# A change to a kernel

A Trainium2 kernel in raw Bass. Each change is traced through the code before it is run; then its result is given, and at the end why.

## The inputs

From the reference program:

~~~python
kernel_name = 'mk_gnn_preln_d2_gnn_r8_5d7da8'
~~~

The reference program's inputs, by name, type and shape:

~~~text
x: float32 [6250, 512]
src: int32 [100000]
dst: int32 [100000]
edge_attr_4: float32 [100000, 4]
edge_attr_8: float32 [100000, 8]
L0_gnn_W0: float32 [512, 512]
L0_gnn_b0: float32 [512]
L0_gnn_lw0: float32 [512, 512]
L0_gnn_lb0: float32 [512]
L0_gnn_g0: float32 [512]
L0_gnn_be0: float32 [512]
L0_gnn_W1: float32 [512, 512]
L0_gnn_b1: float32 [512]
L0_gnn_lw1: float32 [512, 512]
L0_gnn_lb1: float32 [512]
L0_gnn_g1: float32 [512]
L0_gnn_be1: float32 [512]
L0_gnn_pw: float32 [512, 512]
L0_gnn_pb: float32 [512]
L1_gnn_W_up0: float32 [128, 128]
L1_gnn_W_up1: float32 [128, 128]
L1_gnn_W_mlp1: float32 [8, 64]
L1_gnn_W_mlp2: float32 [64, 64]
L1_gnn_W_mlp3: float32 [64, 64]
L1_gnn_W_mlp4: float32 [64, 512]
L1_gnn_W_out0: float32 [256, 128]
L1_gnn_W_out1: float32 [256, 128]
~~~

## The kernel

This version passes the check below. Parts that the changes do not touch are left out, as marked.

~~~python
from contextlib import ExitStack
import concourse.bass as bass
from concourse import mybir
P = 128
N, D, E = 6250, 512, 100000
NW = (N + P - 1) // P
NPAD = NW * P
TAIL = N - (NW - 1) * P
NT = 784
NG = NT // 2
NB = 8
NF = 4
NU = 4
KC = D // P
HID = 64
RB = 8
# ... lines 17 to 23 left out
F16 = mybir.dt.float16
I32 = mybir.dt.int32
X = mybir.AxisListType.X
def build(nc, a, out):
    with ExitStack() as ctx:
        def sb(name, shape, dt=F32):
            return ctx.enter_context(nc.sbuf_tensor(name, shape, dt))
        def sem(name):
# ... lines 32 to 38 stand in the diff
        up_d = dram("up_d", (NPAD, D))
        ext_d = dram("ext_d", (2, NG))
        rng_d = dram("rng_d", (NW, 2), I32)
        bank = [ctx.enter_context(nc.psum_tensor(f"bank{i}", [P, D], F32)) for i in range(8)]
        src_i = sb("src_i", [P, NT], I32)
        dst_f = sb("dst_f", [P, NT])
        y_t = sb("y_t", [P, NT * 4])
        ident = sb("ident", [P, P])
# ... lines 47 to 50 left out
        rdeg = sb("rdeg", [P, NW])
        dinv = sb("dinv", [P, NW])
        dinv2 = sb("dinv2", [P, NW])
        rng = sb("rng", [1, 2 * NW], I32)
# ... lines 55 to 61 stand in the diff
        w1 = sb("w1", [2 * RB, P])
# ... lines 63 to 68 stand in the diff
        ring_h = ring[:, :].bitcast(F16).rearrange("p (b k n) -> p b k n", b=NB, k=2)
        ring_u = ring[:, 0:NU * 2 * D].rearrange("p (b k n) -> p b k n", b=NU, k=2)
        early = [ring[:, i * NT:(i + 1) * NT] for i in range(5)]
        dst_i, hi_i, lo_i = (t.bitcast(I32) for t in early[0:3])
        hi_f, lo_f = early[3:5]
        dst_g = ring[0:NG // 4, 5 * NT:5 * NT + 1024].bitcast(I32)
# ... lines 75 to 85 stand in the diff
        rcol_i = sb("rcol_i", [NW, 2], I32)
        iota_i = sb("iota_i", [P, P], I32)
        pid_i = sb("pid_i", [P, 1], I32)
        pid = sb("pid", [P, 1])
        ef = sb("ef", [2 * RB, 2, D])
# ... lines 91 to 96 stand in the diff
        t32 = sb("t32", [P, 2, D])
        tout = sb("tout", [P, 2, 2 * D], F16)
        st = sb("st", [P, 2, 6])
        mv = sb("mv", [P, 2, 8])
        ohp = sb("ohp", [P, NB, 2, P], F16)
# ... lines 102 to 109 left out
        AT = sb("AT", [P, 8, P])
# ... lines 111 to 113 left out
        xs = sb("xs", [P, D])
        xT = sb("xT", [P, KC, P])
        xw = sb("xw", [P, D])
# ... lines 117 to 124 stand in the diff
        q2 = hB[:, 0, 0:256].rearrange("p (k n) -> p k n", k=2)
        q0 = hB[:, 1, :].rearrange("p (b k n) -> p b k n", b=2, k=2)
        mA, mB, mT = agg, hw, AT
        def s(name):
            return sem(name)
        s_edge, s_small, s_big = s("edges_in"), s("small_weights_in"), s("big_weights_in")
        s_gext, s_extst, s_extld, s_rst, s_rld = (s("ext_ready"), s("ext_stored"), s("ext_loaded"),
                                                  s("ranges_stored"), s("ranges_loaded"))
        s_cst, s_wz, s_wsc, s_rcol = s("constants_ready"), s("weights_zeroed"), s("weights_scaled"), s("ranges_ready")
        ef_in = [s(f"ef_in{i}") for i in range(2)]
# ... lines 135 to 140 stand in the diff
        t_st = [s(f"table0_stored{i}") for i in range(2)]
        n_st1, n_sd1, n_rs1, n_h, n_st2, n_sd2, n_rs2, n_t, n_out = (
            s("norm_stats1"), s("norm_std1"), s("norm_scale1"), s("norm_relu"), s("norm_stats2"),
            s("norm_std2"), s("norm_scale2"), s("norm_table_scaled"), s("norm_table_ready"))
        n_g, n_t32, n_hi = s("norm_times_g"), s("norm_table_f32"), s("norm_table_high")
        def peeled(eng, stages):
            depth = max(d for d, _ in stages)
            for w in range(depth + 1):
                for d, f in stages:
                    if w - d >= 0:
                        f(w - d)
            with eng.Fori(depth + 1, NW) as w:
                for d, f in stages:
                    f(w - d)
            for w in range(NW, NW + depth):
                for d, f in stages:
                    if w - d < NW:
                        f(w - d)
        def after(eng, sm, w, per=1):
            if isinstance(w, int):
                if w > 0:
                    eng.wait_ge(sm, w * per)
            else:
                eng.wait_ge(sm, w * per)
# ... lines 165 to 172 left out
        def window_range(eng, w):
            at = w * 2
# ... lines 175 to 191 left out
            with eng.Fori(2, NW - 1) as w:
                window(w)
            window(NW - 1)
# ... lines 195 to 204 stand in the diff
        G = [gcn_sems(0), gcn_sems(1)]
        w_bank = [[bank[2], bank[3]], [bank[7], bank[5]]]
        m_bank = [bank[4], bank[6]]
        M = {k: s("tp_" + k) for k in (
            "idx_ready", "w_done", "w13", "t2", "q0", "p2", "u_used", "w_read", "onehot", "seg_done",
            "sum_done", "mA", "mB", "turned", "mT_a", "mT_b", "o_done", "x1_in", "out_ready", "stored")}
# ... lines 211 to 213 left out
        def _(sp):
# ... lines 215 to 220 left out
            sp.dma_start(wo[:, 0:2, :], a["W_out0"].rearrange("(c p) n -> p c n", p=P)).then_inc(s_small, 16)
            sp.dma_start(wo[:, 2:4, :], a["W_out1"].rearrange("(c p) n -> p c n", p=P)).then_inc(s_small, 16)
            sp.wait_ge(s_wz, 3)
            for t, k, n in ((w1, "W_mlp1", RB), (w2, "W_mlp2", HID), (w3, "W_mlp3", HID)):
                for h in range(2):
                    sp.dma_start(t[h * n:(h + 1) * n, h * HID:(h + 1) * HID], a[k]).then_inc(s_small, 16)
            for h in range(2):
                for c, f in enumerate((0, 2, 1, 3)):
                    sp.dma_start(w4[h * HID:(h + 1) * HID, c * P:(c + 1) * P],
# ... lines 230 to 243 stand in the diff
                        sp.wait_ge(n_h, j * 2 - 1 + b)
                    sp.dma_start(xin[:, b, :], a["x"][bass.ds((j * 2 + b) * P, P), :]).then_inc(x_in[b], 16)
            def store_table(j):
                for b in range(2):
                    sp.wait_ge(n_out, j * 2 + 1 + b)
                    sp.dma_start(tab_d[0][bass.ds((j * 2 + b) * P, P), :], tout[:, b, :]).then_inc(t_st[b], 16)
# ... lines 250 to 254 left out
            sp.dma_start(xin[0:TAIL, 0, :], a["x"][N - TAIL:N, :]).then_inc(x_in[0], 16)
            store_table(NW // 2 - 1)
            sp.wait_ge(n_out, NW)
            sp.dma_start(tab_d[0][(NW - 1) * P:, :], tout[:, 0, :]).then_inc(t_st[0], 16)
            sp.wait_ge(t_st[0], 16 * (NW // 2 + 1))
            sp.wait_ge(t_st[1], 16 * (NW // 2))
            for L in range(2):
# ... lines 262 to 265 left out
                def store_r(w, S=S):
                    sp.wait_ge(S["relu_done"], w + 1)
                    sp.dma_start(rows(r0_d, w), r[:, :]).then_inc(S["r_stored"], 16)
                def store_tab(w, S=S):
# ... lines 270 to 280 left out
                def store_x1(w, S=S):
                    sp.wait_ge(S["x1_ready"], w + 1)
                    sp.dma_start(rows(x1_d, w), x1[:, :]).then_inc(S["x1_stored"], 16)
                def store_up(w, S=S):
                    sp.wait_ge(S["up_ready"], w + 1)
                    sp.dma_start(rows(up_d, w), uo[:, :]).then_inc(S["up_stored"], 16)
                c = sp.alloc_register(f"sp_gcn{L}_count")
                sp.reg_mov(c, 1)
                def relay(w, S=S, c=c):
                    lo, hi = window_range(sp, w)
                    with sp.Fori(lo, hi) as g:
                        n = sp.snap(c)
                        def arrived(b):
                            sp.wait_ge(S["got"][b], sp.snap((n + (NF - 1)) // NF * 32))
                            sp.nop().then_inc(S["arrived"], 1)
                            sp.reg_add(c, c, 1)
                        pick(sp, sp.snap(n % NF), 0, NF, arrived)
                def load_ef(j):
                    for b in range(2):
                        if not isinstance(j, int) or j > 0:
                            sp.wait_ge(m1, j * 2 - 1 + b)
# ... lines 302 to 320 stand in the diff
                lo, hi = window_range(sp, w)
                with sp.Fori(lo, hi) as g:
                    n = sp.snap(c)
                    def load(b):
                        sp.wait_ge(M["w_done"], n)
                        sp.reg_add(c, c, 1)
                        sp.dma_start(hid[:, b, :], hid_d[bass.ds(g, 1), :, :].rearrange("g p e -> p (g e)")).then_inc(
                            M["hid_in"][b], 16)
                    pick(sp, sp.snap(n % 2), 0, 2, load)
            def load_x1(w):
                after(sp, M["out_ready"], w)
                sp.dma_start(xw[:, :], rows(x1_d, w)).then_inc(M["x1_in"], 16)
            def store_out(w):
                sp.wait_ge(M["out_ready"], w + 1)
                if isinstance(w, int) and w == NW - 1:
                    sp.dma_start(out[N - TAIL:N, :], x1[0:TAIL, :]).then_inc(M["stored"], 16)
                else:
                    sp.dma_start(rows(out, w), x1[:, :]).then_inc(M["stored"], 16)
            peeled(sp, [(0, hidden), (2, store_out), (1, load_x1)])
            sp.wait_ge(M["stored"], 16 * NW)
        @block.gpsimd
        def _(g_):
            g_.iota(iota_i[:, :], [[1, P]], base=0, channel_multiplier=0).then_inc(s_cst, 1)
            g_.iota(pid_i[:, :], [[1, 1]], base=0, channel_multiplier=1).then_inc(s_cst, 1)
            g_.iota(asc_i[:, :], [[1, NG]], base=1, channel_multiplier=0).then_inc(s_cst, 1)
# ... lines 346 to 351 stand in the diff
            def norm_tiles(j, bs):
                for b in bs:
                    g_.wait_ge(n_t, j * 2 + 1 + b)
                    g_.tensor_tensor(tn[:, b, :], tn[:, b, :], bia["g0"][:, :], ALU.mult).then_inc(n_g, 1)
                for b in bs:
                    g_.wait_ge(n_hi, j * 2 + 1 + b)
                    g_.tensor_tensor(tout[:, b, D:], t32[:, b, :], tout[:, b, 0:D], ALU.subtract).then_inc(n_out, 1)
            looped(g_, lambda j: norm_tiles(j, (0, 1)), NW // 2)
            norm_tiles(NW // 2, (0,))
            def gathers(S, table, name, buffers, ring_v, idx_t, idx_by_pool):
# ... lines 362 to 365 left out
                def body(w):
                    lo, hi = window_range(g_, w)
                    with g_.Fori(lo, hi) as g:
                        n = g_.snap(c)
                        if idx_by_pool:
                            g_.wait_ge(S["u_used"], n)
# ... lines 372 to 376 left out
                        def gather(b):
# ... lines 378 to 381 left out
                            for k in range(2):
                                g_.indirect_dma_start(ring_v[:, b, k, :], None, table,
                                                      bass.IndirectOffsetOnAxis(idx_t[:, b, k:k + 1], 0)).then_inc(S["got"][b % len(S["got"])], 16)
                        pick(g_, g_.snap(n % buffers), 0, buffers, gather)
                peeled(g_, [(0, body)])
            g_.wait_ge(s_edge, 64)
            g_.wait_ge(s_rld, 16)
            g_.wait_ge(t_st[0], 16 * (NW // 2 + 1))
            g_.wait_ge(t_st[1], 16 * (NW // 2))
            gathers(G[0], tab_d[0], "gcn0", NB, ring_h, idx, False)
            g_.wait_ge(G[0]["tab_stored"], 16 * NW)
            gathers(G[1], tab_d[1], "gcn1", NB, ring_h, idx, False)
            g_.wait_ge(G[1]["up_stored"], 16 * NW)
            gathers(M, up_d, "tp", NU, ring_u, idx, True)
        @block.scalar
        def _(ac):
            ac.wait_ge(s_small, 16 * (len(bia) + 4 + 6 + 8))
            ac.mul(w1[:, :], w1[:, :], RB ** -0.5)
            for t in (w2, w3):
                ac.mul(t[:, :], t[:, :], SILU_2MOM * HID ** -0.5)
            ac.mul(w4[:, 0:3 * P], w4[:, 0:3 * P], SILU_2MOM * HID ** -0.5)
            ac.mul(w4[:, 3 * P:], w4[:, 3 * P:], SILU_2MOM * HID ** -0.5 * 3 ** -0.5)
            ac.mul(wup[:, :, :], wup[:, :, :], P ** -0.5)
# ... lines 405 to 412 stand in the diff
                    ac.activation(mv[:, b, 2:3], mv[:, b, 1:2], ACT.Sqrt, bias=eps[:, 0:1]).then_inc(n_sd1, 1)
                for b in bs:
                    ac.wait_ge(n_rs1, base + 1 + b)
                    ac.activation(hrel[:, b, :], xin[:, b, :], ACT.Relu, bias=mv[:, b, 4:5],
                                  scale=mv[:, b, 3:4]).then_inc(n_h, 1)
# ... lines 418 to 420 left out
                for b in bs:
                    ac.wait_ge(n_rs2, base + 1 + b)
                    ac.activation(tn[:, b, :], hrel[:, b, :], ACT.Identity, bias=mv[:, b, 4:5],
                                  scale=mv[:, b, 3:4]).then_inc(n_t, 1)
                for b in bs:
                    ac.wait_ge(n_t32, base + 1 + b)
                    after(ac, t_st[b], j, 16)
                    ac.copy(tout[:, b, 0:D], t32[:, b, :]).then_inc(n_hi, 1)
# ... lines 429 to 431 left out
            for L in range(2):
# ... lines 433 to 441 left out
                def copy_at(w, S=S):
# ... lines 443 to 452 left out
                def std(w, S=S):
                    ac.wait_ge(S["stats"], w + 1)
                    ac.activation(mv[:, 0, 2:3], mv[:, 0, 1:2], ACT.Sqrt, bias=eps[:, 0:1]).then_inc(S["std"], 1)
                def scaled(w, S=S):
                    ac.wait_ge(S["scale"], w + 1)
                    ac.activation(tn[:, 0, :], r[:, :], ACT.Identity, bias=mv[:, 0, 4:5],
                                  scale=mv[:, 0, 3:4]).then_inc(S["tn"], 1)
                def high(w, S=S):
# ... lines 461 to 467 left out
                def relu_h(w, S=S):
                    ac.wait_ge(S["scale"], w + 1)
                    after(ac, S["h_turned"], w)
                    ac.activation(hrel[:, 0, :], x1[:, :], ACT.Relu, bias=mv[:, 0, 4:5],
                                  scale=mv[:, 0, 3:4]).then_inc(S["h_ready"], 1)
                def copy_hT(w, S=S):
                    ac.wait_ge(S["h_turned"], w + 1)
                    after(ac, S["up_done"], w)
                    ac.copy(hT[:, :, :], bank[6][:, :].rearrange("p (c n) -> p c n", c=4)).then_inc(S["hT_ready"], 1)
                def up_out(w, S=S):
                    ac.wait_ge(S["up_done"], w + 1)
                    after(ac, S["up_stored"], w, 16)
                    ac.copy(uo[:, :], bank[7][:, :]).then_inc(S["up_ready"], 1)
# ... lines 481 to 486 left out
                def act2(j):
                    for b in range(2):
                        ac.wait_ge(m2, j * 2 + 1 + b)
                        if not isinstance(j, int) or j > 0:
                            ac.wait_ge(m3, j * 2 - 1 + b)
# ... lines 492 to 500 stand in the diff
                else:
                    peeled(ac, [(1, self_high), (2, copy_at), (4, copy_xT), (6, copy_hT), (7, up_out), (3, relu_r), (5, std),
                                (5, relu_h), (0, aggregate)])
# ... lines 504 to 510 stand in the diff
            def weigh(g):
                n = ac.snap(c)
                def pair(u):
                    b = u % 2
                    ac.wait_ge(M["u_used"], n + (NU - 2))
                    ac.copy(yg[:, b, :], y_t[:, bass.ds(g * 8, 8)])
                    ac.drain()
                    ac.wait_ge(M["got"][u], ac.snap((n + (NU - 1)) // NU * 32))
                    for k in range(2):
                        ins = ac.mul(q0[:, b, k, :], ring_u[:, u, k, P:2 * P], yg[:, b, 4 * k + 1:4 * k + 2])
                    ins.then_inc(M["q0"], 1)
                    ac.wait_ge(M["w_done"], n + 2)
                    ac.wait_ge(M["u_used"], n + (NU - 1))
                    for k in range(2):
                        ins = ac.mul(w13[:, k, :], w_bank[k][0][:, 0:2 * P], yg[:, b, 4 * k:4 * k + 1])
                    ins.then_inc(M["w13"], 1)
                    ac.wait_ge(M["t2"], n)
                    ac.wait_ge(M["seg_done"], n)
                    for k in range(2):
                        for m in range(3):
                            ins = ac.mul(msg[:, b, k, 1, P + m * P:2 * P + m * P], t2[:, k, :],
# ... lines 532 to 560 left out
        def _(ve):
            ve.wait_ge(s_edge, 64)
            ve.tensor_scalar(hi_i[:, :], dst_i[:, :], 7, None, ALU.arith_shift_right)
            ve.tensor_scalar(lo_i[:, :], dst_i[:, :], 127, None, ALU.bitwise_and)
            ve.tensor_copy(dst_f[:, :], dst_i[:, :])
            for h in range(2):
                dg = dst_g[:, :].rearrange("p (q e) -> p q e", q=4)
                ve.tensor_reduce(ext[:, h, :], dg, X, ALU.min if h == 0 else ALU.max)
            ve.drain()
# ... lines 570 to 576 stand in the diff
            ve.tensor_copy(wlo[:, :], wlo_i[:, :])
            ve.drain()
            ve.tensor_scalar(ident[:, :], iota[:, :], pid[:, 0:1], None, ALU.is_equal)
            ve.wait_ge(s_small, 16 * (len(bia) + 4 + 6 + 8))
# ... lines 581 to 585 left out
            ve.drain()
            ve.scalar_tensor_tensor(out=rtmp2[:, :], in0=extb[:, 1, :], scalar=wlo[:, 0:1], in1=rtmp[:, :],
                                    op0=ALU.is_ge, op1=ALU.mult)
            ve.drain()
            ve.tensor_reduce(rcol[:, 5:6], rtmp2[:, :], X, ALU.max)
            ve.drain()
            ve.tensor_scalar(rcol[:, 6:7], rcol[:, 5:6], -1.0, float(NG), ALU.mult, ALU.add)
            ve.scalar_tensor_tensor(out=rtmp2[:, :], in0=extb[:, 0, :], scalar=rcol[:, 4:5], in1=asc[:, :],
                                    op0=ALU.is_lt, op1=ALU.mult)
            ve.drain()
            ve.tensor_scalar(rcol[:, 0:1], rcol[:, 6:7], float(NG - 2), None, ALU.min)
            ve.tensor_reduce(rcol[:, 5:6], rtmp2[:, :], X, ALU.max)
            ve.drain()
            ve.scalar_tensor_tensor(out=rcol[:, 1:2], in0=rcol[:, 0:1], scalar=2.0, in1=rcol[:, 5:6],
# ... lines 600 to 621 stand in the diff
                        ve.wait_ge(oh_used, j * 2 - 1 + b)
                    at = bass.ds((j * 2 + b) * 8, 8)
                    ve.tensor_tensor(ohl[:, b, :, :], iota[:, :].unsqueeze(1).broadcast_to([P, 8, P]),
                                     lo_f[:, at].unsqueeze(2).broadcast_to([P, 8, P]), ALU.is_equal)
                    ve.tensor_tensor(ohh[:, b, :, :], iota[:, 0:NW].unsqueeze(1).broadcast_to([P, 8, NW]),
                                     hi_f[:, at].unsqueeze(2).broadcast_to([P, 8, NW]), ALU.is_equal).then_inc(oh_rdy, 1)
# ... lines 628 to 631 left out
            ve.reciprocal(dinv[:, :], rdeg[:, :])
            ve.drain()
            ve.tensor_tensor(dinv2[:, :], dinv[:, :], dinv[:, :], ALU.mult)
            for L in range(2):
                ve.tensor_scalar(dup[:, L, :], dinv[:, :], bound[:, L, 6:7], None, ALU.mult)
                ve.tensor_scalar(dse[:, L, :], dinv[:, :], bound[:, L, 5:6], None, ALU.mult)
# ... lines 638 to 643 stand in the diff
                return ve.bn_aggr(mv[:, b, 0:2], st[:, b, :])
            def scale(b, dcol=None):
                ve.reciprocal(mv[:, b, 3:4], mv[:, b, 2:3])
                ve.drain()
                if dcol is not None:
                    ve.tensor_tensor(mv[:, b, 3:4], mv[:, b, 3:4], dcol, ALU.mult)
                    ve.drain()
                return ve.scalar_tensor_tensor(out=mv[:, b, 4:5], in0=mv[:, b, 0:1], scalar=-1.0, in1=mv[:, b, 3:4],
                                               op0=ALU.mult, op1=ALU.mult)
            def affine(b, dst, g, be, dcol):
                ve.tensor_tensor(tn[:, b, :], tn[:, b, :], g[:, :], ALU.mult)
                ve.drain()
                return ve.scalar_tensor_tensor(out=dst, in0=be[:, :], scalar=dcol, in1=tn[:, b, :],
                                               op0=ALU.mult, op1=ALU.add)
            def norm_tiles(base, j, bs):
                for b in bs:
                    ve.wait_ge(x_in[b], (j + 1) * 16)
                    stats(xin[:, b, :], b).then_inc(n_st1, 1)
# ... lines 662 to 679 left out
            for L in range(2):
# ... lines 681 to 684 left out
                def onehots(w, S=S, c=c):
                    lo, hi = window_range(ve, w)
                    ve.drain()
# ... lines 688 to 697 left out
                    ve.drain()
                    ve.tensor_scalar(iota_w[:, :], iota_w[:, :], float(P), None, ALU.add)
                def self_rows(w, S=S, L=L):
                    ve.wait_ge(S["self_high"], w + 1)
                    after(ve, S["turned"], w)
                    ve.scalar_tensor_tensor(out=hw[:, :], in0=tw[:, D:], scalar=col(rse[:, L, :], w), in1=hw0[:, :],
                                            op0=ALU.mult, op1=ALU.add)
                    ve.drain()
# ... lines 706 to 711 stand in the diff
                    ve.tensor_copy(AT[:, 4:8, :], bank[2][:, :].rearrange("p (c n) -> p c n", c=4)).then_inc(S["at_b"], 1)
                def add_bias(w, S=S, L=L):
                    ve.wait_ge(S["dense_done"], w + 1)
                    after(ve, S["relu_done"], w)
                    ve.tensor_tensor(yb[:, :], bank[3][:, :], bia["b0" if L == 0 else "b1"][:, :],
                                     ALU.add).then_inc(S["y_read"], 1)
                def second_norm(w, S=S):
                    ve.wait_ge(S["relu_done"], w + 1)
                    stats(r[:, :], 0).then_inc(S["stats"], 1)
                    ve.wait_ge(S["std"], w + 1)
                    scale(0, col(dup[:, 1, :], w)).then_inc(S["scale"], 1)
                    ve.wait_ge(S["tn"], w + 1)
                    affine(0, t32[:, 0, :], bia["g1"], bia["be1"], col(dup[:, 1, :], w)).then_inc(S["t32"], 1)
                    ve.wait_ge(S["high"], w + 1)
                    ve.tensor_tensor(tout[:, 0, D:], t32[:, 0, :], tout[:, 0, 0:D], ALU.subtract).then_inc(S["tout"], 1)
                def project_in(w, S=S):
                    ve.wait_ge(S["relu_done"], w + 1)
                    ve.wait_ge(S["r0_in"], (w + 1) * 16)
                    after(ve, S["xs_turned"], w)
                    ve.tensor_tensor(xs[:, :], r[:, :], r0w[:, :], ALU.add).then_inc(S["xs_ready"], 1)
                def residual(w, S=S):
                    ve.wait_ge(S["x_in"], (w + 1) * 16)
                    ve.wait_ge(S["proj_done"], w + 1)
                    after(ve, S["x1_stored"], w, 16)
                    after(ve, S["h_ready"], w)
                    ve.tensor_tensor(x1[:, :], bank[5][:, :], bia["pb"][:, :], ALU.add)
                    ve.drain()
                    ve.tensor_tensor(x1[:, :], x1[:, :], xw[:, :], ALU.add).then_inc(S["x1_ready"], 1)
                    ve.drain()
                    stats(x1[:, :], 0).then_inc(S["stats"], 1)
# ... lines 742 to 748 stand in the diff
            ve.reg_mov(c, 1)
            ve.wait_ge(G[1]["x1_stored"], 16 * NW)
            ve.wait_ge(G[1]["up_ready"], NW)
            ve.nop().then_inc(M["u_used"], NU)
            ve.nop().then_inc(M["w_read"], 1)
            ve.tensor_copy(iota_w[:, :], iota[:, :])
            lo_r, hi_r = ve.alloc_register("dve_tp_lo"), ve.alloc_register("dve_tp_hi")
            def messages(g):
                n = ve.snap(c)
                def pair(ub):
# ... lines 759 to 767 left out
                    ve.drain()
# ... lines 769 to 774 left out
                    for k in range(2):
                        ins = ve.tensor_tensor(t2[:, k, :], w_bank[k][1][:, 0:P], u[:, k, 0:P], ALU.mult)
                    ins.then_inc(M["t2"], 1)
                    ve.drain()
                    for k in range(2):
                        ins = ve.tensor_tensor(msg[:, b, k, 1, 0:P], q2[:, k, :], w_bank[k][1][:, P:2 * P], ALU.mult)
                    ins.then_inc(M["w_read"], 1)
                    ve.wait_ge(M["w13"], n + 1)
                    for k in range(2):
                        ve.tensor_tensor(msg[:, b, k, 0, 0:P], w13[:, k, 0:P], u[:, k, 0:P], ALU.mult)
                        ins = ve.tensor_tensor(msg[:, b, k, 0, P:].rearrange("p (m u) -> p m u", m=3),
# ... lines 786 to 824 left out
            ve.drain()
# ... lines 826 to 829 left out
        def _(pe):
            pe.wait_ge(s_wsc, 1)
            def touch(t, n, start):
                return pe.matmul(t, zeros[:, 0:P], zeros[:, 0:n], start=start, stop=not start, skip_group_check=True)
            def degrees(j, b):
                pe.wait_ge(oh_rdy, j * 2 + 1 + b)
                for t in range(8):
                    ins = pe.matmul(bank[6][:, 0:NW], ohl[:, b, t, :], ohh[:, b, t, :], start=False, stop=False,
                                    skip_group_check=True)
                ins.then_inc(oh_used, 1)
            def histogram(j):
                degrees(j, 0)
                degrees(j, 1)
# ... lines 843 to 849 stand in the diff
                S = G[L]
                WC, WL = (W["W0"], W["lw0"]) if L == 0 else (W["W1"], W["lw1"])
                c = pe.alloc_register(f"pe_gcn{L}_count")
                pe.reg_mov(c, 1)
                pe.nop().then_inc(S["used"], NB)
                pe.nop().then_inc(S["arrived"], NF)
                def edge_sum(w, S=S, c=c):
# ... lines 857 to 859 left out
                    with pe.Fori(lo, hi) as g:
                        n = pe.snap(c)
                        pe.wait_ge(S["arrived"], n + NF)
                        at = pe.snap(n % NB * 2)
                        for k in range(2):
                            for h in range(2):
                                ins = pe.matmul(bank[0][:, :], ohp_k[:, bass.ds(at + k, 1), :].rearrange("p b n -> p (b n)"),
                                                ring_k[:, bass.ds((at + k) * 2 + h, 1), :].rearrange("p b n -> p (b n)"),
                                                start=False, stop=False, skip_group_check=True)
                        ins.then_inc(S["used"], 1)
                        pe.reg_add(c, c, 1)
                    touch(bank[0][:, :], D, False).then_inc(S["sum_done"], 1)
                def turn(w, S=S):
# ... lines 873 to 875 left out
                    for i in range(8):
                        sr = (agg if i < 4 else hw)[:, (i % 4) * P:(i % 4 + 1) * P]
                        ins = pe.transpose(bank[1 + i // 4][:, (i % 4) * P:(i % 4 + 1) * P], sr, ident[:, :])
                    ins.then_inc(S["turned"], 1)
                def dense(w, S=S, WC=WC, WL=WL):
# ... lines 881 to 883 left out
                    for i in range(8):
                        ins = pe.matmul(bank[3][:, :], AT[:, i, :], (WC if i < 4 else WL)[:, i % 4, :],
                                        start=(i == 0), stop=(i == 7))
                    ins.then_inc(S["dense_done"], 1)
                def turn_xs(w, S=S):
                    pe.wait_ge(S["xs_ready"], w + 1)
                    after(pe, S["xT_ready"], w)
                    for i in range(4):
                        ins = pe.transpose(bank[4][:, i * P:(i + 1) * P], xs[:, i * P:(i + 1) * P], ident[:, :])
                    ins.then_inc(S["xs_turned"], 1)
                def project(w, S=S):
                    pe.wait_ge(S["xT_ready"], w + 1)
                    after(pe, S["x1_ready"], w)
                    for i in range(4):
                        ins = pe.matmul(bank[5][:, :], xT[:, i, :], W["pw"][:, i, :], start=(i == 0), stop=(i == 3))
                    ins.then_inc(S["proj_done"], 1)
                def turn_h(w, S=S):
                    pe.wait_ge(S["h_ready"], w + 1)
                    after(pe, S["hT_ready"], w)
                    for i in range(4):
                        sr = hrel[:, 0, 0:P] if i == 0 else hrel[:, 0, P:].rearrange("p (u m) -> p m u", m=3)[:, i - 1, :]
                        ins = pe.transpose(bank[6][:, i * P:(i + 1) * P], sr, ident[:, :])
                    ins.then_inc(S["h_turned"], 1)
                def up(w, S=S):
                    pe.wait_ge(S["hT_ready"], w + 1)
                    after(pe, S["up_ready"], w)
                    for i in range(4):
                        ins = pe.matmul(bank[7][:, i * P:(i + 1) * P], hT[:, i, :], wup[:, min(i, 1), :], start=True, stop=True)
# ... lines 912 to 926 left out
                def layer3(j):
                    for b in range(2):
# ... lines 929 to 931 left out
                        if isinstance(j, int):
                            pe.wait_ge(a1, min(2 * j + 6, NG // 4))
                        else:
                            pe.wait_ge(a1, j * 2 + 6)
                        pe.matmul(bank[4 + b][:, :], w3[:, :], hB[:, b, :], start=True, stop=True).then_inc(m3, 1)
                if L == 0:
                    peeled(pe, [(2, layer2), (0, edge_sum), (1, turn), (3, layer3), (2, dense), (0, layer1),
                                (4, lambda w: None)])
                    pe.wait_ge(a3, NG // 4)
# ... lines 941 to 944 left out
            pe.wait_ge(G[1]["up_ready"], NW)
            pe.wait_ge(G[1]["agg_ready"], NW)
            pe.wait_ge(G[1]["x1_ready"], NW)
            pe.nop().then_inc(M["w_done"], 2)
            pe.nop().then_inc(M["seg_done"], 2)
            def edge_weights(n, b):
                pe.wait_ge(M["hid_in"][b], 16 if isinstance(n, int) else pe.snap((n + 1) // 2 * 16))
                pe.wait_ge(M["w_read"], n)
# ... lines 953 to 960 stand in the diff
                pe.wait_ge(M["p2"], n + 1)
                for k in range(2):
                    for h in range(2):
                        ins = pe.matmul(bank[h][:, :], oh[:, b, k, :], msg[:, b, k, h, :], start=False, stop=False,
                                        skip_group_check=True)
                ins.then_inc(M["seg_done"], 1)
            def turn_m(w):
# ... lines 968 to 972 left out
                for i in range(8):
                    sr = (mA if i < 4 else mB)[:, (i % 4) * P:(i % 4 + 1) * P]
                    ins = pe.transpose(m_bank[i // 4][:, (i % 4) * P:(i % 4 + 1) * P], sr, ident[:, :])
                ins.then_inc(M["turned"], 1)
            def out_product(w):
# ... lines 978 to 980 left out
                for i in range(4):
# ... lines 982 to 984 left out
                    ins = pe.matmul(o, mT[:, second, :], wo[:, 1 if i == 0 else 3, :], start=False, stop=True)
# ... lines 986 to 1049 left out
~~~

## The check

Each version is built for the chip and then run in the instruction-level simulator with its race detector on. The run must end, and the outputs must be finite and agree with the reference within bounds. A version can fail by a data race, a semaphore race, a deadlock, NaN or inf, wrong values, a read of memory that it has not written, or a refusal by the build. The simulator fills memory that was never written with NaN and refuses most reads of bytes that still belong to an earlier tile.

## Change 1, to the kernel above

~~~diff
--- before.py
+++ after.py
@@ -32,7 +32,7 @@
             return ctx.enter_context(nc.semaphore(name))
         def dram(name, shape, dt=F32):
             return nc.dram_tensor(name, shape, dt).ap()
-        hid_d = dram("hid_d", (NG, P, P))
+        hid_d = dram("hid_d", (NG, P, 2 * P), F16)
         tab_d = [dram("tab0_d", (NPAD, 2 * D), F16), dram("tab1_d", (NPAD, 2 * D), F16)]
         r0_d = dram("r0_d", (NPAD, D))
         x1_d = dram("x1_d", (NPAD, D))
@@ -55,7 +55,8 @@
         dup = sb("dup", [P, 2, NW])
         dse = sb("dse", [P, 2, NW])
         rse = sb("rse", [P, 2, NW])
-        bound = sb("bound", [P, 2, 8])
+        bound = sb("bound", [P, 4, 8])
+        peak = sb("peak", [P, 12])
         dense_w = sb("dense_w", [P, 5, KC, D])
         W = {k: dense_w[:, i, :, :] for i, k in enumerate(("W0", "lw0", "W1", "lw1", "pw"))}
         wup = sb("wup", [P, 2, P])
@@ -63,6 +64,8 @@
         w2 = sb("w2", [P, P])
         w3 = sb("w3", [P, P])
         w4 = sb("w4", [P, D])
+        w4h = sb("w4h", [P, D], F16)
+        w4l = sb("w4l", [P, D], F16)
         wo = sb("wo", [P, 4, P])
         bia = {k: sb("v_" + k, [P, D]) for k in ("b0", "lb0", "g0", "be0", "b1", "lb1", "g1", "be1", "pb")}
         ring = sb("ring", [P, NB * 2 * D])
@@ -75,11 +78,6 @@
         ohl = sb("ohl", [P, 2, 8, P], BF16)
         ohh = sb("ohh", [P, 2, 8, NW], BF16)
         ext = sb("ext", [NG // 4, 2, 4])
-        extb = sb("extb", [NW, 2, NG])
-        asc = sb("asc", [NW, NG])
-        asc_i = sb("asc_i", [NW, NG], I32)
-        rtmp = sb("rtmp", [NW, NG])
-        rtmp2 = sb("rtmp2", [NW, NG])
         wlo = sb("wlo", [NW, 1])
         wlo_i = sb("wlo_i", [NW, 1], I32)
         rcol = sb("rcol", [NW, 8])
@@ -91,6 +89,8 @@
         hA = sb("hA", [P, 2, D])
         hB = sb("hB", [P, 2, D])
         hC = sb("hC", [P, 2, D])
+        hH = sb("hH", [P, 2, D], F16)
+        hL = sb("hL", [P, 2, D], F16)
         xin = sb("xin", [P, 2, D])
         hrel = sb("hrel", [P, 2, D])
         tn = sb("tn", [P, 2, D])
@@ -117,8 +117,13 @@
         x1 = sb("x1", [P, D])
         hT = sb("hT", [P, KC, P])
         uo = sb("uo", [P, D])
+        ones, absw, diag = AT[:, 0, :], AT[:, 1:4, :], AT[:, 4:6, :]
+        extb = tout[0:NW, :, :].rearrange("p b n -> p (b n)").bitcast(F32)[:, 0:2 * NG].rearrange("p (a g) -> p a g", a=2)
+        asc, asc_i, rtmp, rtmp2 = (t[0:NW, 0:NG] for t in (xw, x1, uo, xs))
+        asc_i = asc_i.bitcast(I32)
         msg = dense_w[:, 0:2, :, :].rearrange("p a (k h) n -> p a k h n", k=2)
-        hid = hC[:, 0, 0:256].rearrange("p (b n) -> p b n", b=2)
+        hid = hC[:, 0, 0:256].bitcast(F16).rearrange("p (b n) -> p b n", b=2)
+        ef_all = dense_w[:, 1:5, :, :].rearrange("p a c n -> p (a c n)")[:, 0:2 * RB * NG]
         yg = hC[:, 1, 0:16].rearrange("p (b n) -> p b n", b=2)
         w13 = hA[:, 0, :].rearrange("p (k n) -> p k n", k=2)
         t2, q1 = (hA[:, 1, i * 256:(i + 1) * 256].rearrange("p (k n) -> p k n", k=2) for i in range(2))
@@ -135,6 +140,10 @@
         hid_out = [s(f"hid_out{i}") for i in range(2)]
         m1, m2, m3 = s("radial1_sum"), s("radial2_sum"), s("radial3_sum")
         a1, a2, a3 = s("radial1_act"), s("radial2_act"), s("radial3_act")
+        h_hi, h_lo = s("hidden_high"), s("hidden_low")
+        p_ef, p_efm, p_abs, p_diag, p_sum, p_scale, p_w4h = (
+            s("edge_feats_in"), s("edge_feats_peak"), s("radial_abs"), s("peaks_diagonal"), s("peaks_spread"),
+            s("hidden_scales"), s("w4_high"))
         oh_rdy, oh_used = s("degree_onehot_ready"), s("degree_onehot_used")
         deg_sum, deg_ready, deg_sq = s("degree_summed"), s("dinv_ready"), s("degree_root")
         x_in = [s(f"x_in{i}") for i in range(2)]
@@ -195,10 +204,12 @@
         block = ctx.enter_context(nc.Block())
         def gcn_sems(L):
             names = ("used", "onehot", "arrived", "sum_done", "agg_ready", "self_in", "self_high", "self_done",
-                     "turned", "at_a", "at_b", "dense_done", "y_read", "relu_done", "r_stored", "tab_stored",
-                     "stats", "std", "scale", "tn", "t32", "high", "tout", "r0_in", "xs_ready", "xs_turned", "xT_ready",
-                     "proj_done", "x_in", "x1_ready", "x1_stored", "h_ready", "h_turned", "hT_ready", "up_done",
-                     "up_ready", "up_stored")
+                     "turned", "at_a", "at_b", "dense_done", "y_read", "relu_done", "stats", "std", "scale")
+            if L == 0:
+                names += ("r_stored", "tab_stored", "tn", "t32", "high", "tout")
+            else:
+                names += ("r0_in", "xs_ready", "xs_turned", "xT_ready", "proj_done", "x_in", "x1_ready", "x1_stored",
+                          "h_ready", "h_turned", "hT_ready", "up_done", "up_ready", "up_stored")
             S = {k: s(f"gcn{L}_{k}") for k in names}
             S["got"] = [s(f"gcn{L}_gathered{k}") for k in range(NF)]
             return S
@@ -230,14 +241,17 @@
                                  a["W_mlp4"][:, f * P:(f + 1) * P]).then_inc(s_small, 16)
             sp.wait_ge(s_gext, 1)
             sp.dma_start(ext_d.rearrange("a (p q) -> p a q", q=4), ext[:, :, :]).then_inc(s_extst, 16)
-            for k in W:
-                sp.dma_start(W[k][:, :, :], a[k].rearrange("(c p) n -> p c n", p=P)).then_inc(s_big, 16)
+            sp.dma_start(ef_all, a["ef_t"].rearrange("r (q n) -> (r q) n", q=8)).then_inc(p_ef, 16)
+            sp.dma_start(W["W0"][:, :, :], a["W0"].rearrange("(c p) n -> p c n", p=P)).then_inc(s_big, 16)
             sp.wait_ge(s_extst, 16)
             sp.dma_start(extb[:, :, :], ext_d.rearrange("(o a) g -> o a g", o=1).broadcast_to([NW, 2, NG])).then_inc(s_extld, 16)
             sp.wait_ge(s_rcol, 1)
             sp.dma_start(rng_d, rcol_i[:, :]).then_inc(s_rst, 16)
             sp.wait_ge(s_rst, 16)
             sp.dma_start(rng[:, :], rng_d.rearrange("(o w) k -> o (w k)", o=1)).then_inc(s_rld, 16)
+            sp.wait_ge(p_efm, 1)
+            for k in ("lw0", "W1", "lw1", "pw"):
+                sp.dma_start(W[k][:, :, :], a[k].rearrange("(c p) n -> p c n", p=P)).then_inc(s_big, 16)
             def load_x(j):
                 for b in range(2):
                     if not isinstance(j, int) or j > 0:
@@ -302,19 +316,23 @@
                         sp.dma_start(ef[:, b, :], a["ef_t"][:, bass.ds((j * 2 + b) * D, D)]).then_inc(ef_in[b], 16)
                 def store_hid(j):
                     for b in range(2):
-                        sp.wait_ge(a3, j * 2 + 1 + b)
-                        sp.dma_start(hid_d[bass.ds((j * 2 + b) * 4, 4), :, :].rearrange("g p e -> p g e"),
-                                     hC[:, b, :].rearrange("p (g e) -> p g e", g=4)).then_inc(hid_out[b], 16)
+                        sp.wait_ge(h_lo, j * 2 + 1 + b)
+                        for k in range(2):
+                            for i, t in enumerate((hH, hL)):
+                                sp.dma_start(hid_d[bass.ds((j * 2 + b) * 4, 4), i * HID:(i + 1) * HID,
+                                                   k * P:(k + 1) * P].rearrange("g p e -> p g e"),
+                                             t[k * HID:(k + 1) * HID, b, :].rearrange("p (g e) -> p g e", g=4)
+                                             ).then_inc(hid_out[b], 16)
                 if L == 0:
-                    peeled(sp, [(0, relay), (0, load_ef), (0, self_rows), (4, store_hid), (3, store_r), (3, store_tab)])
+                    peeled(sp, [(0, relay), (0, load_ef), (4, store_hid), (0, self_rows), (3, store_r), (3, store_tab)])
                     sp.wait_ge(S["r_stored"], 16 * NW)
                     sp.wait_ge(S["tab_stored"], 16 * NW)
                 else:
                     peeled(sp, [(0, relay), (0, self_rows), (2, load_r0), (5, store_x1), (4, load_x), (7, store_up)])
                     sp.wait_ge(S["x1_stored"], 16 * NW)
                     sp.wait_ge(S["up_stored"], 16 * NW)
-            sp.wait_ge(hid_out[0], 16 * (NG // 8))
-            sp.wait_ge(hid_out[1], 16 * (NG // 8))
+            sp.wait_ge(hid_out[0], 64 * (NG // 8))
+            sp.wait_ge(hid_out[1], 64 * (NG // 8))
             c = sp.alloc_register("sp_tp_count")
             sp.reg_mov(c, 1)
             def hidden(w):
@@ -346,6 +364,7 @@
             g_.iota(wlo_i[:, :], [[1, 1]], base=0, channel_multiplier=P).then_inc(s_cst, 1)
             g_.memset(eps[:, :], EPS).then_inc(s_cst, 1)
             g_.memset(zeros[:, :], 0.0).then_inc(s_cst, 1)
+            g_.memset(ones[:, :], 1.0).then_inc(s_cst, 1)
             g_.memset(w1[:, :], 0.0).then_inc(s_wz, 1)
             g_.memset(w2[:, :], 0.0).then_inc(s_wz, 1)
             g_.memset(w3[:, :], 0.0).then_inc(s_wz, 1)
@@ -405,8 +424,14 @@
             ac.mul(wo[:, :, :], wo[:, :, :], (2 * P) ** -0.5 / AVG)
             ac.drain()
             ac.nop().then_inc(s_wsc, 1)
+            ac.activation(absw[0:2 * RB, 0, :], w1[:, :], ACT.Abs).then_inc(p_abs, 1)
+            ac.activation(absw[:, 1, :], w2[:, :], ACT.Abs).then_inc(p_abs, 1)
+            ac.activation(absw[:, 2, :], w3[:, :], ACT.Abs).then_inc(p_abs, 1)
             ac.wait_ge(deg_ready, 1)
             ac.activation(rdeg[:, :], rdeg[:, :], ACT.Sqrt).then_inc(deg_sq, 1)
+            ac.wait_ge(p_scale, 1)
+            ac.mul(w4h[:, :], w4[:, :], bound[:, 3, 6:7]).then_inc(p_w4h, 1)
+            ac.mul(wo[:, :, :], wo[:, :, :], peak[:, 10:11])
             def norm_tiles(base, j, bs):
                 for b in bs:
                     ac.wait_ge(n_st1, base + 1 + b)
@@ -492,9 +517,14 @@
                         ac.activation(hB[:, b, :], bank[6 + b][:, :], ACT.Silu).then_inc(a2, 1)
                 def act3(j):
                     for b in range(2):
-                        after(ac, hid_out[b], j, 16)
+                        if not isinstance(j, int) or j > 0:
+                            ac.wait_ge(h_lo, j * 2 - 1 + b)
                         ac.wait_ge(m3, j * 2 + 1 + b)
                         ac.activation(hC[:, b, :], bank[4 + b][:, :], ACT.Silu).then_inc(a3, 1)
+                    for b in range(2):
+                        after(ac, hid_out[b], j, 64)
+                        ac.wait_ge(a3, j * 2 + 1 + b)
+                        ac.mul(hH[:, b, :], hC[:, b, :], bound[:, 2, 6:7]).then_inc(h_hi, 1)
                 if L == 0:
                     peeled(ac, [(1, act1), (1, self_high), (2, copy_at), (3, relu_r), (3, std), (3, scaled), (3, high),
                                 (0, aggregate), (2, act2), (3, act3), (4, lambda w: None)])
@@ -504,7 +534,7 @@
             c = ac.alloc_register("act_tp_count")
             ac.reg_mov(c, 1)
             for b in range(2):
-                ac.wait_ge(hid_out[b], 16 * (NG // 8))
+                ac.wait_ge(hid_out[b], 64 * (NG // 8))
             ac.nop().then_inc(M["w13"], 1)
             ac.nop().then_inc(M["p2"], 1)
             lo_r, hi_r = ac.alloc_register("act_tp_lo"), ac.alloc_register("act_tp_hi")
@@ -570,7 +600,7 @@
             ve.nop().then_inc(s_gext, 1)
             ve.tensor_copy(hi_f[:, :], hi_i[:, :])
             ve.tensor_copy(lo_f[:, :], lo_i[:, :])
-            ve.wait_ge(s_cst, 6)
+            ve.wait_ge(s_cst, 7)
             ve.tensor_copy(iota[:, :], iota_i[:, :])
             ve.tensor_copy(pid[:, :], pid_i[:, :])
             ve.tensor_copy(asc[:, :], asc_i[:, :])
@@ -600,22 +630,30 @@
                                     op0=ALU.add, op1=ALU.max)
             ve.drain()
             ve.tensor_copy(rcol_i[:, :], rcol[:, 0:2]).then_inc(s_rcol, 1)
+            def power_of_two(i):
+                ve.drain()
+                ve.tensor_scalar(bound[:, i, 3:4], bound[:, i, 2:3], 1e-30, None, ALU.max)
+                ve.drain()
+                ve.tensor_scalar(bound[:, i, 4:5].bitcast(I32), bound[:, i, 3:4].bitcast(I32), 0x7F800000, None,
+                                 ALU.bitwise_and)
+                ve.drain()
+                ve.tensor_scalar(bound[:, i, 5:6], bound[:, i, 4:5], 2.0 ** -14, None, ALU.mult)
+                ve.drain()
+                ve.reciprocal(bound[:, i, 6:7], bound[:, i, 5:6])
             for L in range(2):
                 for i, k in enumerate((f"g{L}", f"be{L}")):
                     ve.tensor_reduce(bound[:, L, i:i + 1], bia[k][:, :], X, ALU.max, apply_absolute_value=True)
                 ve.drain()
                 ve.scalar_tensor_tensor(out=bound[:, L, 2:3], in0=bound[:, L, 0:1], scalar=22.7, in1=bound[:, L, 1:2],
                                         op0=ALU.mult, op1=ALU.add)
-                ve.drain()
-                ve.tensor_scalar(bound[:, L, 3:4], bound[:, L, 2:3], 1e-30, None, ALU.max)
-                ve.drain()
-                ve.tensor_scalar(bound[:, L, 4:5].bitcast(I32), bound[:, L, 3:4].bitcast(I32), 0x7F800000, None,
-                                 ALU.bitwise_and)
-                ve.drain()
-                ve.tensor_scalar(bound[:, L, 5:6], bound[:, L, 4:5], 2.0 ** -14, None, ALU.mult)
-                ve.drain()
-                ve.reciprocal(bound[:, L, 6:7], bound[:, L, 5:6])
-            ve.drain()
+                power_of_two(L)
+            ve.wait_ge(p_ef, 16)
+            ve.tensor_reduce(peak[:, 0:1], ef_all, X, ALU.max, apply_absolute_value=True).then_inc(p_efm, 1)
+            ve.wait_ge(s_wsc, 1)
+            ve.tensor_reduce(peak[:, 1:2], w4[:, :], X, ALU.max, apply_absolute_value=True)
+            ve.drain()
+            for i in range(2):
+                ve.tensor_scalar(diag[:, i, :], ident[:, :], peak[:, i:i + 1], None, ALU.mult).then_inc(p_diag, 1)
             def degree_onehots(j):
                 for b in range(2):
                     if not isinstance(j, int):
@@ -638,6 +676,24 @@
                 ve.tensor_scalar(rse[:, L, :], rdeg[:, :], bound[:, L, 5:6], None, ALU.mult)
             ve.drain()
             ve.nop().then_inc(deg_ready, 1)
+            ve.wait_ge(p_sum, 1)
+            ve.tensor_reduce(peak[:, 2:4], bank[0][:, 0:2 * P].rearrange("p (i n) -> p i n", i=2), X, ALU.max)
+            ve.tensor_reduce(peak[:, 4:7], bank[1][:, 0:3 * P].rearrange("p (i n) -> p i n", i=3), X, ALU.max)
+            ve.drain()
+            ve.tensor_tensor(peak[:, 7:8], peak[:, 2:3], peak[:, 4:5], ALU.mult)
+            ve.tensor_tensor(peak[:, 8:9], peak[:, 5:6], peak[:, 6:7], ALU.mult)
+            ve.tensor_copy(bound[:, 3, 2:3], peak[:, 3:4])
+            ve.drain()
+            ve.tensor_tensor(bound[:, 2, 2:3], peak[:, 7:8], peak[:, 8:9], ALU.mult)
+            power_of_two(2)
+            power_of_two(3)
+            ve.drain()
+            ve.tensor_tensor(peak[:, 10:11], bound[:, 2, 5:6], bound[:, 3, 5:6], ALU.mult)
+            ve.drain()
+            ve.nop().then_inc(p_scale, 1)
+            ve.wait_ge(p_w4h, 1)
+            ve.scalar_tensor_tensor(out=w4l[:, :], in0=w4[:, :], scalar=bound[:, 3, 6:7], in1=w4h[:, :],
+                                    op0=ALU.mult, op1=ALU.subtract)
             def stats(src, b):
                 ve.bn_stats(st[:, b, :], src)
                 ve.drain()
@@ -706,6 +762,11 @@
                     ve.wait_ge(S["agg_ready"], w + 1)
                     ve.scalar_tensor_tensor(out=agg[:, :], in0=hw[:, :], scalar=col(dinv2, w), in1=agg[:, :],
                                             op0=ALU.mult, op1=ALU.add).then_inc(S["self_done"], 1)
+                def hidden_low(j):
+                    for b in range(2):
+                        ve.wait_ge(h_hi, j * 2 + 1 + b)
+                        ve.scalar_tensor_tensor(out=hL[:, b, :], in0=hC[:, b, :], scalar=bound[:, 2, 6:7],
+                                                in1=hH[:, b, :], op0=ALU.mult, op1=ALU.subtract).then_inc(h_lo, 1)
                 def copy_at(w, S=S):
                     ve.wait_ge(S["turned"], w + 1)
                     after(ve, S["dense_done"], w)
@@ -742,7 +803,8 @@
                     ve.wait_ge(S["std"], w + 1)
                     scale(0).then_inc(S["scale"], 1)
                 if L == 0:
-                    peeled(ve, [(0, onehots), (2, copy_at), (1, self_rows), (3, add_bias), (3, second_norm)])
+                    peeled(ve, [(0, onehots), (4, hidden_low), (2, copy_at), (1, self_rows), (3, add_bias),
+                                (3, second_norm)])
                 else:
                     peeled(ve, [(0, onehots), (2, copy_at), (1, self_rows), (3, add_bias), (3, project_in), (5, residual)])
             c = ve.alloc_register("dve_tp_count")
@@ -843,7 +905,15 @@
             touch(bank[6][:, 0:NW], NW, True)
             looped(pe, histogram, NT // 16)
             touch(bank[6][:, 0:NW], NW, False).then_inc(deg_sum, 1)
+            pe.wait_ge(p_diag, 2)
+            pe.wait_ge(p_abs, 3)
+            for i in range(2):
+                pe.matmul(bank[0][:, i * P:(i + 1) * P], ones[:, :], diag[:, i, :], start=True, stop=True)
+            for i, n in enumerate((2 * RB, P, P)):
+                ins = pe.matmul(bank[1][:, i * P:(i + 1) * P], ones[0:n, :], absw[0:n, i, :], start=True, stop=True)
+            ins.then_inc(p_sum, 1)
             pe.wait_ge(s_big, 16 * len(W))
+            pe.wait_ge(p_scale, 1)
             pe.wait_ge(deg_ready, 1)
             pe.wait_ge(s_rld, 16)
             for L in range(2):
@@ -953,8 +1023,9 @@
                 pe.wait_ge(M["w13"], n)
                 for h in range(2):
                     for k in range(2):
-                        ins = pe.matmul(w_bank[k][h][:, 0:2 * P], hid[k * HID:(k + 1) * HID, b, :],
-                                        w4[k * HID:(k + 1) * HID, h * 2 * P:(h + 1) * 2 * P], start=True, stop=True)
+                        o, at = w_bank[k][h][:, 0:2 * P], slice(h * 2 * P, (h + 1) * 2 * P)
+                        pe.matmul(o, hid[:, b, k * P:(k + 1) * P], w4h[:, at], start=True, stop=False)
+                        ins = pe.matmul(o, hid[:, b, k * P:(k + 1) * P], w4l[:, at], start=False, stop=True)
                 ins.then_inc(M["w_done"], 1)
             def sum_pair(n, b):
                 pe.wait_ge(M["u_used"], n + NU)
~~~

### Trace

1. The hunks, in order.
- `hid_d` becomes [392, 128, 256] F16.
- `bound` gains two rows; `peak` [128,12] is new.
- `w4h`, `w4l`, `hH`, `hL` are new F16 tensors.
- `extb`, `asc`, `asc_i`, `rtmp`, `rtmp2` leave their own space and become views of `tout`, `xw`, `x1`, `uo`, `xs`. `ones`, `absw`, `diag` are views of `AT`. `ef_all` views `dense_w[:, 1:5]`; `hid` becomes an F16 view.
- Nine semaphores are added; the gcn names are split per layer.
- Sync queue: loads `ef_all` and `W0` first, the other weights after `p_efm`; `store_hid` issues four DMAs per tile and moves ahead of `self_rows`.
- Pool: memset of `ones`. ACT: `absw`, `w4h`, a rescale of `wo`, and `hH` in `act3`.
- DVE: `s_cst` 7, `power_of_two`, peaks, scales, `w4l`, `hidden_low`.
- PE: spread matmuls in banks 0 and 1, two-part weight matmuls.

2. Space. Removed: 2·392·4 + 4·392·4 = 9408 B per partition. Added: 64 + 48 + 1024 + 1024 + 2048 + 2048 = 6256 B. SBUF use shrinks. Semaphores: layer 0 drops 14 names, layer 1 drops 6, 9 are added, so the count falls.

3. Does any printed line use a dropped name? Layer 0's lists call `store_r`, `store_tab`, `scaled`, `high`, `second_norm`; layer 1's call `load_r0`, `project_in`, `residual`, `relu_h`, `up_out`. Outside uses are `G[0]["tab_stored"]` and `G[1]` with `up_stored`, `x1_stored`, `up_ready`, `agg_ready`, `x1_ready`. All exist. The body of `relu_r` is left out, so its names cannot be checked.

4. Aliases in the range search. `extb` needs 784 fp32 = 3136 B of `tout`'s 4096 B. The other views need 392 of 512 columns on 49 partitions. DVE reads them before `rcol_i` is produced. The first later `tout` write is ACT's copy after `n_t32`, which DVE increments afterwards. `xw`, `x1`, `uo`, `xs` are next written in layer 1, `xw` and `uo` behind DVE semaphores, `x1` and `xs` by DVE itself, behind its own drains. Pool's iota into `x1` is covered by `s_cst`: four iotas, `eps`, `zeros`, `ones` make 7.

5. `ef_all`: 16 rows × 50176 columns, split q=8, gives 128 partitions × 6272; 2·8·392 = 6272, inside 8192. The overlaid weights `lw0`, `W1`, `lw1`, `pw` load only after `sp.wait_ge(p_efm, 1)`, carried by the reduce itself. `W0` is slot 0, disjoint. `s_big` still totals 80.

6. Could startup deadlock? Sync waits `p_efm`; DVE reaches it after `s_rcol` and needs `p_ef`, issued before. DVE then waits `s_wsc`; ACT gives it after `s_small`, all issued earlier. PE needs `p_diag` 2 (DVE, before the degree loop) and `p_abs` 3 (ACT, before `deg_ready`). DVE waits `p_sum` after `deg_ready`; ACT and PE wait `p_scale` after that. A straight chain with no cycle.

7. Spread matmuls: `ones` transposed times `diag` puts `peak[n]` on every partition; the max over n is the global peak. `absw` gives column L1 sums, K=16 for `w1`. `ones` was ordered through DVE's `s_cst` wait and `p_diag`. Bank conflict? DVE reads banks 0 and 1 after `p_sum`, and PE stops at `p_scale`, given after drains. `AT` is next overwritten by `copy_at`, after `turned`, which follows PE's `p_scale`. Each group is start and stop in one matmul, so the second `start=True` clearing bank 0's bits harms no data: the Trainium skill's PSUM page says bits are cleared, not data.

8. DVE dependent reads. `power_of_two` opens with a drain and drains between its steps; its final reciprocal is followed by a drain before any read (the next call, or the one before `peak[:, 10:11]`). The deleted drain after the layer loop: the next `bound` readers, `dup` and `dse`, come after the drain following the `w4` reduce. A further drain precedes the `p_scale` nop. Columns: 2 ef, 3 w4, 4 to 6 the three layers; `bound[2]` holds ef·w1·w2·w3, `bound[3]` the w4 peak.

9. Range in F16? With B in [2^e, 2^(e+1)) and scale 2^(e-14), the scaled values stay below 2^15, under the F16 maximum. |silu(x)| ≤ |x| makes the L1 product a true bound. If it is loose by a thousand, values are near 32 and the low part near 0.016, still well represented. No inf arises.

10. Does the split weight product restore the right value? `hid_d` rows 0–63 are high, 64–127 low, columns k·128+e. The store shapes match: [64,4,128] both sides. `w4` holds the same 64 rows twice, so K=128 sums (hi+lo)·w4h, and the second matmul adds w4l in the same bank with `start=False`. The missing factor `bound[2,5]`·`bound[3,5]` is `peak[:, 10]`, multiplied into `wo`. The printed messages are linear in the weights (`w13`, `t2`, `q2` each take one factor) and stay fp32.

11. `wo` rescale has no increment of its own; ACT's queue is strict FIFO by the Trainium skill's ScalarE page, but issue order alone is not completion. Is there a later event? ACT runs `ac.drain()` in `weigh` before incrementing `M["q0"]`, long before the output product. `w4l` is likewise followed by many DVE drains and increments.

12. `act3` and `hidden_low`. For j=0 there is no wait. For j=1, b=0: `h_lo` ≥ 1, tile 0 consumed, so `hC` is free. ACT waits its own `a3` before `hH`. `hH` reuse waits `hid_out[b]` ≥ 64j, four DMAs of 16 per trip. `hL` reuse is covered because `h_hi` comes after that wait. Can one full count be met by mixed increments? Trip j's stores are issued only after `h_lo` of j, behind the wait for 64j, so no. Last: 64·49 on each, as `64 * (NG // 8)`. The tp phase overwrites `hC` only after that.

13. Pipeline deadlock, trip w=20. DVE's `hidden_low(16)` needs ACT `act3(16)`, at ACT's step 19. That step needs DVE step 19 (`second_norm(16)`), PE `layer3(16)` at step 19, `h_lo` of 15 from DVE step 19, and `hid_out` of 15 from sync step 19. Sync's `store_hid(15)` needs `h_lo` of 15 and, in sync's own step 19, only `relay(19)` and `load_ef(19)`, before `self_rows(19)`. PE `layer3(16)` needs `a1` ≥ 38, `act1(18)`, first in ACT step 19. PE's `edge_sum(19)` needs `onehots(19)`, ahead of `hidden_low(15)`, which itself needs ACT step 18 only. No ring. DVE's depth becomes 4; the layer-0 lists of sync, ACT and PE already have 4, and trips 49 to 52 drain these four.

14. Operand legality. The DVE reduces take one PSUM input; both matmul operands are F16; partition starts are 0 or 64; Pool never touches PSUM. `ac.mul` with a [P,1] scale is already used with `yg`. The skill lists abs among the filler functions of every table set.

15. Weighing. The riskiest new access is the `hH`/`hL` reuse across three engines and the stores; it closes with `after(ac, hid_out[b], j, 64)` and the `h_lo` wait. No printed line produces a fault; the residue is the unprinted `relu_r`. The version is expected to pass.

Verdict before the run: it passes the check (chance of passing: 85 in 100).

### Result

The version passed the check. It also gave the right result on a Trainium2 chip.

## Why change 1 passed

A near version failed with a data race:

~~~text
PsumBankConflict: PSUM bank conflict (core 0): DVE READ(bank0) and the earlier PE WRITE(bank0) both use PSUM bank 0, partitions 0-31, and nothing orders them: the earlier instruction is PE instruction #792 and engine DVE is only synchronized with PE instructions through #791.
Prior Instruction I-7957 :  PE Matmult out=[dt.float32@bank0_set:[[512, 128], [1, 512]]] in=[dt.bfloat16@zeros_set:[[512, 128], [1, 512]], dt.bfloat16@zeros_set:[[512, 128], [1, 128]]] start_tensor_calc=True stop_tensor_calc=False tile_size=(128, 128) tile_position=(0, 0) 
[cut]
~~~

From that version to this one:

~~~diff
--- before.py
+++ after.py
@@ -325,5 +325,5 @@
                                              ).then_inc(hid_out[b], 16)
                 if L == 0:
-                    peeled(sp, [(0, relay), (0, load_ef), (0, self_rows), (5, store_hid), (3, store_r), (3, store_tab)])
+                    peeled(sp, [(0, relay), (0, load_ef), (4, store_hid), (0, self_rows), (3, store_r), (3, store_tab)])
                     sp.wait_ge(S["r_stored"], 16 * NW)
                     sp.wait_ge(S["tab_stored"], 16 * NW)
@@ -914,4 +914,5 @@
             ins.then_inc(p_sum, 1)
             pe.wait_ge(s_big, 16 * len(W))
+            pe.wait_ge(p_scale, 1)
             pe.wait_ge(deg_ready, 1)
             pe.wait_ge(s_rld, 16)
~~~

The place most easily broken is bank 0 between the spread matmuls and the first edge sum. DVE reads `bank[0][:, 0:2 * P]` only after `ve.wait_ge(p_sum, 1)`, while PE, having raised `p_sum`, is free to go on to the edge sums, which also use bank 0. The other waits there, on `s_big`, `deg_ready` and `s_rld`, do not follow the read: DVE raises `deg_ready` before it even waits for `p_sum`. Only `pe.wait_ge(p_scale, 1)` holds PE, because DVE raises `p_scale` after both reduces and several drains. The same line covers DVE's read of bank 1 against the later `turn`.

The near version lacks that line. Its message names a DVE read of bank 0 and a PE matmul of `zeros` over 512 columns with the start flag set, PE instruction #792, while DVE is ordered only through #791. That matmul fits `touch` opening the first edge sum; its call is in left-out lines, so this is likely. #791 is likely the matmul carrying `p_sum`.

The deciding rule is in the message and in the Trainium skill's PSUM page: two engines on one bank and quadrant must be ordered, and the hardware does not arbitrate. No run of the near version on a chip is shown.

The trace in hindsight. Step 7 decided it: "DVE reads banks 0 and 1 after `p_sum`, and PE stops at `p_scale`, given after drains". The near version's message confirms that this wait carries the order. Step 15 ranked the `hH`/`hL` reuse as riskiest; the near run failed at the bank instead, though step 7 had already closed it.

Step 11 names the wrong page: the strict FIFO order of ACT's queue stands on the PSUM and TensorE pages, not on the ScalarE page; its conclusion, which rests on the later drain, holds. Step 15 names too small a residue. Recounted: 9408 B removed, 6256 B added; 20 semaphore names dropped, 9 added; `s_cst` 7; 64 increments per tile and trip, 49 trips.

The unprinted `relu_r` body, left open in step 3, is settled for this check by the pass; so are the bodies of `aggregate` and `self_high`, which both layers also call, which are left out too, and which steps 3 and 15 do not name.

To carry over. When a change borrows PSUM banks for a short setup product that another engine reads, check that the matmul engine waits, before its next write to those banks, for an increment that stands on that read or on a later compute instruction of the reading engine, or that is raised after that read and a drain; an earlier increment of the reading engine does not serve.
